# A change to a kernel

A Trainium2 kernel in raw Bass for eight cores. Each change is traced through the code before it is run; then its result is given, and at the end why.

## The inputs

The reference program's inputs, by name, type and shape, before any split over the cores:

~~~text
L0_attn_x: float32 [8, 1024, 256]
L0_attn_Wq_down: float32 [256, 1024]
L0_attn_Wk_down: float32 [256, 1024]
L0_attn_Wv_down: float32 [256, 1024]
L0_attn_Wq_up_c: float32 [64, 8]
L0_attn_Wq_up_e: float32 [64, 8]
L0_attn_Wk_up_c: float32 [64, 8]
L0_attn_Wk_up_e: float32 [64, 8]
L0_attn_Wv_up: float32 [64, 16]
L0_attn_Wc: float32 [256, 256]
L0_ffn_Win: float32 [256, 64]
L0_ffn_bin_: float32 [64]
L0_ffn_W1: float32 [64, 16]
L0_ffn_b1: float32 [64, 16]
L0_ffn_W2: float32 [64, 16]
L0_ffn_b2: float32 [64]
L0_ffn_Wout: float32 [64, 256]
L0_ffn_bout: float32 [256]
L0_c: float32 [8, 256]
L0_wmod: float32 [256, 1536]
L1_attn_W_in: float32 [1024, 256]
L1_attn_conv_w: float32 [512, 4]
L1_attn_conv_b: float32 [512]
L1_attn_A_log: float32 [16]
L1_attn_D: float32 [512]
L1_attn_W_x: float32 [96, 512]
L1_attn_W_dt: float32 [512, 64]
L1_attn_b_dt: float32 [512]
L1_attn_W_out: float32 [256, 512]
L1_ffn_W_exp: float32 [256, 1024]
L1_ffn_b_exp: float32 [1024]
L1_ffn_up_weights: float32 [10, 512, 2, 2]
L1_ffn_up_bias: float32 [1024]
L1_ffn_down_weights: float32 [10, 512, 2, 2]
L1_ffn_W_con: float32 [1024, 256]
L1_ffn_b_con: float32 [256]
L1_ffn_down_bias: float32 [256]
L1_c: float32 [8, 256]
L1_wmod: float32 [256, 1536]
~~~

## The kernel

This version passes the check below. Parts that the changes do not touch are left out, as marked.

~~~python
from contextlib import ExitStack
import concourse.bass as bass
from concourse import mybir
P = 128
ALU = mybir.AluOpType
ACT = mybir.ActivationFunctionType
F32 = mybir.dt.float32
BF16 = mybir.dt.bfloat16
I32 = mybir.dt.int32
AX_X = mybir.AxisListType.X
MASKED = -1e30
LN_EPS = 1e-5
HALF = 512
DONE = 10 ** 6
class Count:
    def __init__(self, sem, per, unit=1):
        self.sem, self.per, self.unit, self.made = sem, per, unit, 0
    def step(self, ins):
        self.made += 1
        ins.then_inc(self.sem, self.unit)
    def at(self, n):
        return n * self.unit
class After:
    def __init__(self, count, before):
        self.sem, self.step, self.count, self.before = count.sem, count.step, count, before
    def at(self, n):
        return self.count.at(self.before + n)
def adaln_kernel(nc, t):
    T, C = t["out"].shape
    H, L, DH, DE = 16, 64, 16, 8
    NT, CT, NH = T // P, C // P, T // HALF
    SCALE = float(DH) ** -0.5
    M, J = 64, 16
    DI, TAPS = t["L1_attn_conv_w"].shape
    R = t["L1_attn_W_dtT"].shape[0]
    S = t["L1_attn_A_log"].shape[0]
    DTL = DI // P
    F = t["L1_ffn_W_expT"].shape[0]
    FT = F // P
    LOW, HIGH = P.bit_length() - 1, FT.bit_length() - 1
    LOW_W = sum(FT * 2 ** (lv + 1) for lv in range(LOW))
# ... lines 42 to 53 stand in the diff
              for h in range(g * HG, (g + 1) * HG) for q in range(half * NT // NH, (half + 1) * NT // NH)
              for a in range(0, (q + 1) * P, HALF)]
    first_part = [min(n for n, part in enumerate(SPARTS) if part[0] == u) for u in range(len(UNITS))]
    parts_to = first_part[1:] + [len(SPARTS)]
# ... lines 58 to 73 stand in the diff
        return half * SECOND + M_UNIT[half] * g + M_PACE[half] * (n - first_part[u])
    def unit_time(u):
        return max_time(parts_to[u] - 1) + 0.6
# ... lines 77 to 87 stand in the diff
        sems = {}
        def ev(name):
            if name not in sems:
                sems[name] = ctx.enter_context(nc.semaphore(name))
            return sems[name]
        counts = []
        def count(name, per, unit=1):
            counts.append((name, Count(ev(name), per, unit)))
            return counts[-1][1]
        PS = ctx.enter_context(nc.psum_tensor("PS", [P, 8, 512], F32))
        ident = sb("ident", [P, P])
# ... lines 99 to 101 left out
        cos = sb("cos", [P, T])
# ... lines 103 to 109 left out
        w1, b1, w2 = (ffn0_rows[:, 2 + n * J:2 + (n + 1) * J] for n in range(3))
        w_out0 = ffn0_rows[:, 2 + 3 * J:]
        diag_w2 = sb("diag_w2", [P, J, P])
# ... lines 113 to 116 left out
        a_neg = sb("a_neg", [P, S])
# ... lines 118 to 133 left out
        X = sb("X", [P, NT, C])
# ... lines 135 to 137 left out
        mod_tile = sb("mod_tile", [P, 3, 2 * CT])
# ... lines 139 to 146 stand in the diff
        path_half = sb("path_half", [P, T // 2])
        xr_last = sb("xr_last", [P, DTL, TAPS - 1])
        h_last = sb("h_last", [P, S, DTL])
# ... lines 150 to 152 left out
        z_tiles = z_places + [sin[:, n * DI:(n + 1) * DI] for n in range(2)]
        scaled_t = [path_half[:, :], w_v[:, :, :].rearrange("p k c -> p (k c)")]
# ... lines 155 to 162 left out
        def part(at, cols, dt=F32, rows=P):
            words = cols if dt == F32 else cols // 2
            assert at + words <= ARENA, (at, words)
            v = arena[0:rows, at:at + words]
            return v if dt == F32 else v.bitcast(dt)
        at = 0
# ... lines 169 to 176 stand in the diff
        c_bc = path_half[:, :].rearrange("p (l k c) -> p l k c", l=2, k=CT)
# ... lines 178 to 189 left out
        V_COLS = NT * H * (DH + 1)
        v_flat = part(16384, V_COLS + 16)
        v_aug = v_flat[:, 0:V_COLS].rearrange("p (i h d) -> p i h d", i=NT, h=H)
        P_AT = 16384 + V_COLS + 16
        rope_e, rope_r, qk_rest, pieces = [], [], [], []
        for at in (8192, P_AT):
# ... lines 196 to 201 left out
        oT = part(P_AT + P_RING * HALF + NT * C, HALF)
        o_rec = recip[:, :, :].rearrange("p a i -> p (a i)").rearrange("p (i h) -> p i h", h=HG)
        def tiles_at(at, n):
            return [part(at + HALF * i, HALF) for i in range(n)]
# ... lines 206 to 213 left out
        def k_half0(g):
            return tiles_at(8192 + 1024 * g, 2)
        def k_half1(g):
            return tiles_at(12288 + 1024 * g, 2)
        sp_c = [k_half0(0), tiles_at(21504, 2)]
# ... lines 219 to 226 stand in the diff
        gl = [dt_t[0] + dtx[0], [v[:, d, :] for v in h_all for d in range(DTL)]]
        def state(n):
            return h_all[n // DTL % 2][:, n % DTL, :]
# ... lines 230 to 234 left out
            return x.rearrange("(i p) c -> p i c", p=P)[:, half_tiles(h), :]
# ... lines 236 to 242 stand in the diff
        norm_ready = count("norm_ready", 1)
# ... lines 244 to 256 left out
        piece3 = count("piece3", 4)
# ... lines 258 to 274 stand in the diff
            c = count(name, NH * per)
            return [After(c, h * per) for h in range(NH)]
        yT_psum, yT_ready = in_a_row("yT_psum", CT), in_a_row("yT_ready", CT)
# ... lines 278 to 280 left out
        g0_ready = in_a_row("g0_ready", 1)
        ffn0_psum, ffn0_added = in_a_row("ffn0_psum", 2), in_a_row("ffn0_added", 2)
# ... lines 283 to 290 stand in the diff
        dtx_ready = in_a_row("dtx_ready", DTL)
# ... lines 292 to 299 left out
        a_ready = count("a_ready", NH * TILES)
        u_ready = count("u_ready", NH * TILES)
        h_ready = count("h_ready", NH * TILES)
# ... lines 303 to 310 stand in the diff
        yg_ready = count("yg_ready", NT)
# ... lines 312 to 324 left out
        def whole(bank):
            return PS[:, bank, :]
# ... lines 327 to 330 left out
        def due(parts):
            return [[next(steps), steps] for steps in parts]
        def advance(parts, until):
            while True:
                first = min(parts, key=lambda part: part[0])
                if first[0] > until:
                    return
                first[0] = next(first[1], DONE)
        def place(h, p):
            return LATE + p if h else FRONT_AT + F_PACE * p
        def at_scan(n):
            return SCAN_AT + SCAN_STEP * n
# ... lines 343 to 346 left out
        def own_step(engine, eng, ins):
            o = own[engine]
            o.step(ins)
# ... lines 350 to 356 stand in the diff
                if PIECE_OF[m][i] == n:
                    rows = slice(ROWS * e + i, KROWS, 2 * ROWS)
# ... lines 359 to 363 left out
        def _(sp):
# ... lines 365 to 373 left out
            sp.dma_start(cos[:, :], t["cos"]).then_inc(ev("rope_loads"), 16)
# ... lines 375 to 379 left out
            sp.dma_start(ones_d, ones_row).then_inc(ev("ones_out"), 16)
# ... lines 381 to 387 left out
            def wait(c, n):
                sp.wait_ge(c.sem, c.at(n))
# ... lines 390 to 394 left out
            for e in range(2):
                wait(piece3, 3 + e)
# ... lines 397 to 409 stand in the diff
                wait(b_out[h], 1)
                for s in range(S):
# ... lines 412 to 425 left out
        def _(pool):
            pool.memset(ones_row, 1.0).then_inc(ev("ones_row_set"), 1)
            pool.memset(ones_f[:, :], 1.0).then_inc(ev("ones_f_set"), 1)
            pool.memset(ident[:, :], 0.0).then_inc(ev("made"), 1)
            pool.memset(mask_qk[:, :], 0.0).then_inc(ev("made"), 1)
            pool.memset(mask_kq[:, :], 0.0).then_inc(ev("made"), 1)
            pool.memset(slots[:, :, :], MASKED).then_inc(ev("made"), 1)
            pool.wait_ge(ev("made"), 4)
            pool.affine_select(out=ident[:, :], in_=ident[:, :], compare_op=ALU.not_equal, fill=1.0, base=0,
                               pattern=[[-1, P]], channel_multiplier=1).then_inc(ev("made"), 1)
            pool.affine_select(out=mask_qk[:, :], in_=mask_qk[:, :], compare_op=ALU.is_ge, fill=MASKED, base=0,
                               pattern=[[-1, P]], channel_multiplier=1).then_inc(ev("made"), 1)
# ... lines 438 to 440 left out
            pool.tensor_copy(identb[:, :], ident[:, :]).then_inc(ev("made"), 1)
# ... lines 442 to 495 left out
            def wait(c, n):
                pool.wait_ge(c.sem, c.at(n))
# ... lines 498 to 564 left out
            def steps(h):
                for d in range(DTL):
                    yield place(h, 74 + 3 * d)
                    wait(dt_corr[h], d + 1)
                    wait(dt_max[h], d + 1)
                    dt_sum[h].step(pool.tensor_tensor(dt_t[h][d], dt_t[h][d], sp_c[h][d % 2], ALU.add))
                for d in range(DTL):
                    yield place(h, 85 + 0.5 * d)
                    wait(dt_ln[h], d + 1)
                    wait(dt_sum[h], d + 1)
                    dt_ready[h].step(pool.tensor_tensor(dt_t[h][d], dt_t[h][d], sp_e[h][d], ALU.add))
                    wait(dt_ready[h], d + 1)
                    dtx_ready[h].step(pool.tensor_tensor(dtx[h][d], dt_t[h][d], xs[h][:, d, :], ALU.mult))
            def inputs():
                for n in range(NH * TILES):
                    yield at_scan(n) - 3
                    h, s, d = n // TILES, n // DTL, n % DTL
                    if n == 0:
                        wait(s_psum, CHUNKS)
                    if n % TILES < DTL:
                        wait(dtx_ready[h], d + 1)
                    wait(bb_in[s % 2], s // 2 + 1)
                    if n >= URING:
                        wait(h_ready, n - URING + 1)
                    u_ready.step(pool.tensor_tensor(u_r[n % URING], dtx[h][d], bb[s % 2], ALU.mult))
            def last_states():
                for s in range(S):
# ... lines 592 to 598 stand in the diff
            act.dma_start(z_first[:, 4, C:C + 3 * 48], t["up_blocks"]).then_inc(ev("bd_loads"), 16)
            act.wait_ge(ev("c_loaded"), 16)
            A(cT[:, :, :], cT[:, :, :], ACT.Silu).then_inc(ev("c_silu"), 1)
# ... lines 602 to 655 left out
            def wait(c, n):
                act.wait_ge(c.sem, c.at(n))
            def norm_odd(n, h):
                act.wait_ge(ev("mod_b_ready"), 2)
                wait(ln_ready[n][h], 1)
                for i in range(h * TH + 1, (h + 1) * TH, 2):
                    ln_odd[n][h].step(A(normal[n][:, i], X[:, i], ACT.Identity, bias=norm[:, 5, i:i + 1],
                                        scale=norm[:, 4, i:i + 1]))
            def norm_turned(n, h):
                l, kind = n // 2, (n % 2) * 2
# ... lines 666 to 669 left out
            def steps(h):
# ... lines 671 to 691 left out
                for d in range(DTL):
                    yield place(h, 53 + 3 * d)
                    wait(xr_psum[h], d + 1)
                    conv0[h].step(A(xs[h][:, d, :], whole(FRONT[h][d % 2]), ACT.Identity, bias=conv_b[:, d:d + 1],
                                    scale=conv_w[:, d, TAPS - 1:TAPS]))
# ... lines 697 to 700 left out
                yield place(h, 69)
                wait(xd_psum[h], 1)
# ... lines 703 to 710 stand in the diff
                    wait(dt_psum[h], d + 1)
                    dt_abs[h].step(A(e, psum, ACT.Abs, bias=b_dt[:, d:d + 1]))
                    dt_max[h].step(A(dt_t[h][d], psum, ACT.Relu, bias=b_dt[:, d:d + 1]))
                    wait(dt_abs[h], d + 1)
                    dt_exp[h].step(A(e, e, ACT.Exp, scale=-1.0))
                yield place(h, 84)
# ... lines 717 to 728 stand in the diff
                    z_kept.step(A(z_tiles[h * TH + i], whole(FRONT[h][i % 2]), ACT.Copy))
            def probabilities():
                for n in range(CHUNKS):
                    yield chunk_time(n) + 0.6
                    wait(s_psum, n + 1)
                    if n >= P_RING:
                        wait(pv_done, n - P_RING + 1)
                    p_ready.step(A(pT[n % P_RING], whole(S_BANKS[n % 2]), ACT.Exp, scale=SCALE))
            def state_rates():
                yield UP_AT + 10
                act.wait_ge(ev("ssm_loads"), 16 * SSM_LOADS)
                A(a_neg[:, :], a_neg[:, :], ACT.Exp).then_inc(ev("a_exp"), 1)
                act.wait_ge(ev("a_exp"), 1)
# ... lines 742 to 765 stand in the diff
                for i in range(h * TH, (h + 1) * TH):
# ... lines 767 to 792 left out
        def _(dve):
            V = nc.vector
            def own_(ins):
                own_step("dve", dve, ins)
# ... lines 797 to 877 left out
            def wait(c, n):
                dve.wait_ge(c.sem, c.at(n))
# ... lines 880 to 930 left out
            third_piece(3)
# ... lines 932 to 988 stand in the diff
                    wait(psum, p + 1)
                    added.step(V.tensor_tensor(X[:, rows, :], source[:, rows, :], pair(FRONT[h][p]), ALU.add))
# ... lines 991 to 1002 left out
            def steps(h):
# ... lines 1004 to 1008 left out
                wait(r0_used[h], J)
# ... lines 1010 to 1014 left out
                for d in range(DTL):
# ... lines 1016 to 1020 left out
                    for j in range(1, TAPS):
                        tap = conv_w[:, d, TAPS - 1 - j:TAPS - j]
                        ins = V.scalar_tensor_tensor(out=x[:, j:], in0=xr[:, 0:HALF - j], scalar=tap, in1=x[:, j:],
                                                     op0=ALU.mult, op1=ALU.add)
                        if h:
                            ins = V.scalar_tensor_tensor(out=x[:, 0:j], in0=xr_last[:, d, TAPS - 1 - j:], scalar=tap,
# ... lines 1027 to 1029 left out
                    if h == 0:
                        ins = V.tensor_copy(xr_last[:, d, :], xr[:, HALF - TAPS + 1:])
# ... lines 1032 to 1036 left out
                for d in range(DTL):
# ... lines 1038 to 1040 left out
                    if d >= 2:
                        wait(dt_sum[h], d - 1)
                    own_(V.tensor_scalar(c, e, 1.0, -1.0, ALU.add, ALU.add))
                    dt_corr[h].step(V.tensor_tensor(c, e, c, ALU.subtract))
            def scans():
                for n in range(NH * TILES):
                    yield at_scan(n)
                    h, at = divmod(n, TILES)
                    wait(a_ready, n + 1)
                    wait(u_ready, n + 1)
                    if n >= HRING:
                        done = (n - HRING) // DTL + 1
                        wait(h_T, done * TH)
# ... lines 1054 to 1060 stand in the diff
                    for j, i in enumerate(ADDED):
                        yield at_scan((s + 1) * DTL + 1 + i) + 0.1
# ... lines 1063 to 1073 stand in the diff
                    yield after_scan(h, 3 + i) + 0.3
                    n = h * TH + i
# ... lines 1076 to 1092 stand in the diff
                yield after_scan(h, 11.5)
# ... lines 1094 to 1097 left out
            def down_weights():
                for r in range(FT // 2):
                    yield END + 2.0 + r
# ... lines 1101 to 1107 stand in the diff
        def _(pe):
            mm, tr = nc.tensor.matmul, nc.tensor.transpose
# ... lines 1110 to 1115 left out
            pe.wait_ge(ev("made"), MADE)
# ... lines 1117 to 1147 left out
            def wait(c, n):
                pe.wait_ge(c.sem, c.at(n))
# ... lines 1150 to 1206 left out
            def last_weights():
                for r in range(FT // 2):
                    yield END + 1.0 + r
                    if r == 0:
                        pe.wait_ge(ev("up_levels"), HIGH * CT)
                        pe.wait_ge(ev("down_levels"), HIGH * CT)
                        wait(p_ready, CHUNKS)
                    else:
                        pe.wait_ge(ev("w_exp_ready"), r)
                        wait(w_con_ready, r)
                    k, f0 = r // 2, (r % 2) * 4
                    for f in range(4):
                        last = tr(PS[:, S_BANKS[0], f * P:(f + 1) * P], w_rows[:, k, f0 + f, :], ident[:, :])
                    last.then_inc(ev("up_T"), 1)
                    for f in (2 * r, 2 * r + 1):
                        last = mm(PS[:, S_BANKS[1], (f % 2) * C:(f % 2 + 1) * C], path[:, f, :], w_con[:, f, :],
                                  start=True, stop=True)
                    last.then_inc(ev("down_psum"), 1)
# ... lines 1225 to 1230 left out
            def q_tile(rows, h, q):
# ... lines 1232 to 1247 stand in the diff
                    if diag:
                        last = mm(PS[:, bank, z - a - P:z - a], identb[:, :], mask_qk[:, :], start=False, stop=True)
                    smax_psum.step(last)
            def maxima_turned():
# ... lines 1252 to 1263 stand in the diff
                        wait(p_ready, n - 1)
                    for hh in range(HG):
# ... lines 1266 to 1271 left out
            def times_v():
                for n, (u, q, k) in enumerate(CHUNK_OF):
# ... lines 1274 to 1294 stand in the diff
                    wait((ln_even, ln_odd)[i % 2][n][h], (i - h * TH) // 2 + 1)
                    for k in range(CT):
# ... lines 1297 to 1311 stand in the diff
                    pe.wait_ge(ev("w_exp_ready"), FT // 2)
                    wait(w_con_ready, FT // 2)
# ... lines 1314 to 1330 left out
                if h == 0:
                    pe.wait_ge(ev("ffn0_loads"), 16 * 3)
                    pe.wait_ge(ev("diag_ready"), 1)
# ... lines 1334 to 1348 left out
                for i in range(TH):
                    rows, out = slice(M * (i // 2), M * (i // 2) + M), PS[:, FRONT[h][i // 2], (i % 2) * C:(i % 2 + 1) * C]
# ... lines 1351 to 1374 left out
                for d in range(DTL):
# ... lines 1376 to 1380 left out
                    if d >= 2:
                        wait(dt_max[h], d - 1)
                    dt_psum[h].step(mm(whole(FRONT[h][d % 2]), w_dt[:, d * P:(d + 1) * P], x_rows[h][0:R, :],
                                       start=True, stop=True))
                    if d == 0:
                        wait(conv_done[h], DTL)
                        for i in range(TH):
# ... lines 1388 to 1403 stand in the diff
                    for k in range(CT):
                        last = mm(whole(FRONT[h][i % 2]), hT[:, k, r * P:(r + 1) * P], w_in1[:, k, DI:2 * DI],
                                  start=(k == 0), stop=(k == CT - 1))
                    z_psum.step(last)
            def turned_states():
                for s in range(NH * S):
                    for i in range(TH):
                        yield at_scan((s + 1) * DTL + i) + 0.1
                        n = s * TH + i
                        if n == 0:
# ... lines 1414 to 1421 stand in the diff
                            wait(h_ready, s * DTL + d + 1)
# ... lines 1423 to 1441 stand in the diff
                    yield after_scan(h, 4 + i) + 0.5
                    if i < TH:
                        n = h * TH + i
                        wait(yg_ready, n + 1)
# ... lines 1446 to 1476 left out
                for i in range(TH):
                    yield after_scan(h, 39 + 4 * i)
                    wait(f_ready[h], FT)
# ... lines 1480 to 1482 left out
                    mm(out, ones_f[:, :], bias_out1[0:1, :], start=True, stop=False)
                    for f in range(FT):
# ... lines 1485 to 1491 stand in the diff
CORES = 8
# ... lines 1493 to 1527 left out
def kernel(**inputs):
# ... lines 1529 to 1554 left out
    rows = [np.asarray(inputs[f"L0_ffn_{n}"]) for n in ("bin_", "b2", "W1", "b1", "W2", "Wout")]
    rows = np.concatenate([r.reshape(r.shape[0], -1) for r in rows], axis=1)
# ... lines 1557 to 1559 left out
    L, DE = up[0][0].shape
# ... lines 1561 to 1572 left out
    T, DE = x.shape[1], 8
    inv = (1.0 / np.float32(10000.0) ** (np.arange(0, DE, 2, dtype=np.float32) / np.float32(DE))).astype(np.float32)
    angle = (np.arange(T, dtype=np.float32)[:, None] * inv[None, :]).astype(np.float32)
    rows = np.repeat(np.concatenate([angle, angle], axis=1).T, 16, axis=0)
# ... lines 1577 to 1582 left out
~~~

## The check

Each version is built for the chip and then run in the instruction-level simulator with its race detector on. The run must end, and the outputs must be finite and agree with the reference within bounds. A version can fail by a data race, a semaphore race, a deadlock, NaN or inf, wrong values, a read of memory that it has not written, or a refusal by the build. The simulator fills memory that was never written with NaN and refuses most reads of bytes that still belong to an earlier tile.

## Change 1, to the kernel above

~~~diff
--- before.py
+++ after.py
@@ -42,12 +42,13 @@
     PIECES = 3
     PIECE_OF = ((0, 0, 0, 1, 1, 2), (0, 1, 2, 0, 1, 0))
     KROWS = len(PIECE_OF[0]) * DH
-    NEAR = KROWS + PIECES
+    NEG_PIECES = 2
+    NEAR = KROWS + NEG_PIECES
     HG = 4
     UNITS = [(g, half) for half in range(NH) for g in range(H // HG)]
     CHUNK_OF = [(u, q, k) for u, (g, half) in enumerate(UNITS) for q in range(half * NT // NH, (half + 1) * NT // NH)
                 for k in range(q + 1)]
-    CHUNKS, P_RING, S_BANKS, O_BANKS, M_BANKS = len(CHUNK_OF), 8, (0, 1), (2, 3), (4, 5)
+    CHUNKS, P_RING, S_BANKS, O_BANK, M_BANKS = len(CHUNK_OF), 8, (0, 1), 2, (3, 4, 5)
     ends = [n for n, (u, q, k) in enumerate(CHUNK_OF) if k == q and q % 4 == 3]
     begun = [0] + [end + 1 for end in ends[:-1]]
     SPARTS = [(u, h, q, a, min(a + HALF, (q + 1) * P)) for u, (g, half) in enumerate(UNITS)
@@ -58,16 +59,16 @@
     ROWS_OF = HG * NT // NH
     MADE, SSM_LOADS = 8, 9
     TILES = S * DTL
-    HRING, URING, A_BANKS, TURN_BANKS = 2 * DTL, 4, (4, 5), (6, 7)
-    SUMMED, SUM_BANKS = (1, 3), (2, 3)
+    HRING, URING, A_BANKS, TURN_BANKS = 2 * DTL, 4, (2, 3, 4, 5), (6, 7)
+    SCALED = (1, 3)
     XR = R + 2 * S
     TH, QU = NT // NH, HALF // 2
-    ADDED = [i for i in range(TH) if i not in SUMMED]
+    ADDED = [i for i in range(TH) if i not in SCALED]
     FRONT, LAST_BANKS = ((6, 7), (0, 1)), ((0, 1), (4, 5))
     LN_BANKS = {1: FRONT, 2: FRONT, 3: ((0, 1), (6, 7))}
     F_BANKS, DOWN_BANKS = ((0, 1), (0, 1, 2, 3)), ((0, 1), (4, 5, 6, 7))
-    M_PACE, M_UNIT, SECOND = (0.47, 0.95), (10.0, 33.0), 40.0
-    C_PACE, LAG = (0.9, 1.2), 2.4
+    M_PACE, M_UNIT, SECOND = (0.48, 0.93), (9.2, 33.0), 38.0
+    C_PACE, C_FIRST, LAG = (0.85, 1.27), (12.5, 64.0), 2.4
     def max_time(n):
         u = SPARTS[n][0]
         g, half = UNITS[u]
@@ -77,11 +78,24 @@
     def chunk_time(n):
         u = CHUNK_OF[n][0]
         g, half = UNITS[u]
-        return half * SECOND + M_UNIT[half] * (g + half) + (5.0 if half else 13.0) + C_PACE[half] * (n - begun[u])
-    VALUES_AT, UP_AT, W2_AT = 1.0, 34.0, 41.0
+        return C_FIRST[half] + M_UNIT[half] * g + C_PACE[half] * (n - begun[u])
+    def out_time(u):
+        return chunk_time(ends[u]) + LAG + 1.0
+    VALUES_AT, UP_AT = 1.0, 34.0
     END = chunk_time(CHUNKS - 1)
-    FRONT_AT, F_PACE, LATE = 56.0, 1.5, END + 5.0
+    FRONT_AT, F_PACE, LATE = 54.0, 1.47, END + 5.0
     SCAN_AT, SCAN_STEP = END + 3.0, 1.60
+    m_order = sorted([(max_time(n), 0, n) for n in range(len(SPARTS))]
+                     + [(unit_time(u) + 0.9, 1, u) for u in range(len(UNITS))]
+                     + [(out_time(u) + 2.0, 2, u) for u in range(len(UNITS))])
+    slot_of = {(kind, n): k for k, (at, kind, n) in enumerate(m_order)}
+    def slot_time(kind, n):
+        return m_order[slot_of[kind, n]][0]
+    def fill_time(kind, n):
+        k = slot_of[kind, n]
+        return m_order[k][0] - 1.5 if k < len(M_BANKS) else m_order[k - len(M_BANKS)][0] + 0.6
+    def slot_bank(kind, n):
+        return M_BANKS[slot_of[kind, n] % len(M_BANKS)]
     with ExitStack() as ctx:
         def sb(name, shape, dt=F32):
             return ctx.enter_context(nc.sbuf_tensor(name, shape, dt))
@@ -139,8 +153,7 @@
         norm = sb("norm", [P, 6, NT])
         slots = sb("slots", [P, H * NT, 2])
         negm = sb("negm", [P, ROWS_OF])
-        n_rest = sb("n_rest", [ROWS_OF, P])
-        n_pieces = sb("n_pieces", [ROWS_OF, PIECES, P], BF16)
+        n_pieces = sb("n_pieces", [ROWS_OF, NEG_PIECES, P], BF16)
         ones_f = sb("ones_f", [1, P])
         recip = sb("recip", [P, 2, NT])
         c_t = sb("c_t", [P, NT, S])
@@ -169,8 +182,8 @@
         wT = [part(at + 8 * C * m, 8 * C).rearrange("p (k c) -> p k c", k=8) for m in range(2)]
         at += 2 * 8 * C
         wT.append(w_in1[:, :, :].rearrange("p k n -> p (k n)").rearrange("p (k c) -> p k c", k=8))
-        ones_row = part(at, 384, BF16)
-        at += 192
+        ones_row = part(at, 2 * P, BF16)
+        at += P
         def flat(tile):
             return tile[:, :, :].rearrange("p a n -> p (a n)")
         wmod = ((flat(X)[:, 0:6 * C], flat(w_con)[:, 0:6 * C]), (flat(w_exp)[:, 0:6 * C], low_w[:, 0:6 * C]))
@@ -219,8 +232,8 @@
         x_rows = [part(25232, HALF, rows=XR), part(22672, HALF, rows=XR)]
         dt_t = [q_half1(0) + k_half1(0), tiles_at(0, DTL)]
         dtx = [q_half1(1) + k_half1(1), tiles_at(2048, DTL)]
-        y_s = [k_half0(1), tiles_at(23184, 1) + tiles_at(24720, 1)]
-        bb = k_half0(2)
+        y_s = [k_half0(1) + k_half0(2), tiles_at(23184, 1) + tiles_at(24720, 2) + tiles_at(21504, 1)]
+        bb = [cos[:, n * HALF:(n + 1) * HALF] for n in range(2)]
         u_r = q_half1(2) + k_half0(3)
         h_all = [part(at, DTL * HALF).rearrange("p (d t) -> p d t", d=DTL) for at in (14336, 7168)]
         yg, ygT = tiles_at(19456, 2), [v.rearrange("p (d t) -> p d t", d=DTL) for v in tiles_at(20480, 2)]
@@ -236,7 +249,7 @@
         def dram(name, shape, dt=F32):
             return nc.dram_tensor(name, shape, dt, kind="Internal").ap()
         b_d = dram("b_d", (S, T))
-        ones_d = dram("ones_d", (P, 384), BF16)
+        ones_d = dram("ones_d", (P, NH * NEG_PIECES * 64), BF16)
         x_loaded = [count(f"x_loaded_{h}", 1, 16) for h in range(NH)]
         x_stored = [count(f"x_stored_{n}", 1, 16) for n in range(NT // 2)]
         own = {"dve": count("dve_own", None), "pool": count("pool_own", None)}
@@ -258,17 +271,15 @@
         stacks_in = [count(f"stacks_in_{h}", 4 * len(PIECE_OF[0]) + (h == 0), 16) for h in range(NH)]
         k_ones_in = count("k_ones_in", 1, 16)
         smax_psum = count("smax_psum", len(SPARTS))
-        smax_read = count("smax_read", len(SPARTS))
+        m_read = count("m_read", len(m_order))
         negm_ready = count("negm_ready", len(UNITS))
         negm_T = count("negm_T", len(UNITS))
-        negm_split = count("negm_split", len(UNITS))
-        negm_in = count("negm_in", PIECES * len(UNITS), 16)
+        negm_in = count("negm_in", NEG_PIECES * len(UNITS), 16)
         s_psum = count("s_psum", CHUNKS)
         p_ready = count("p_ready", CHUNKS)
         pv_done = count("pv_done", CHUNKS)
         oT_ready = count("oT_ready", NH * H // HG)
         o_psum = count("o_psum", NH * H // HG)
-        o_read = count("o_read", NH * H // HG)
         gated = count("gated", 3)
         w_con_ready = count("w_con_ready", FT // 2)
         def in_a_row(name, per):
@@ -283,8 +294,7 @@
         xr_psum, conv0, conv_done = in_a_row("xr_psum", DTL), in_a_row("conv0", DTL), in_a_row("conv_done", DTL)
         xs_ready, xd_psum, x_rows_ready = in_a_row("xs_ready", DTL), in_a_row("xd_psum", 1), in_a_row("x_rows_ready", 1)
         c_psum, c_ready = in_a_row("c_psum", 1), in_a_row("c_ready", 1)
-        d_psum, d_read = in_a_row("d_psum", len(ADDED)), in_a_row("d_read", len(ADDED))
-        d_summed = in_a_row("d_summed", len(SUMMED))
+        d_psum, d_read = in_a_row("d_psum", TH), in_a_row("d_read", TH)
         res_psum, x_added = in_a_row("res_psum", 2 * TH), in_a_row("x_added", 2 * TH)
         dt_psum, dt_max, dt_abs, dt_exp = (in_a_row(f"dt_{n}", DTL) for n in ("psum", "max", "abs", "exp"))
         dt_ln, dt_corr, dt_sum, dt_ready = (in_a_row(f"dt_{n}", DTL) for n in ("ln", "corr", "sum", "ready"))
@@ -303,8 +313,8 @@
         h_T = count("h_T", NH * S * TH)
         h_kept = count("h_kept", S)
         y_added = count("y_added", NH * S * len(ADDED))
-        y_scaled = count("y_scaled", NH * S * len(SUMMED))
-        y_summed = count("y_summed", NH * S * len(SUMMED))
+        y_scaled = count("y_scaled", NH * S * len(SCALED))
+        y_summed = count("y_summed", NH * S * len(SCALED))
         z_psum = count("z_psum", NT)
         z_kept = count("z_kept", NT)
         z_ready = count("z_ready", NT)
@@ -350,7 +360,7 @@
             eng.wait_ge(o.sem, o.at(o.made))
         ROWS = len(PIECE_OF[0])
         def ones_of(half):
-            return ones_d.rearrange("a c -> (a c)").rearrange("(a n x) -> a n x", a=NH, n=PIECES)[half]
+            return ones_d.rearrange("a c -> (a c)").rearrange("(a n x) -> a n x", a=NH, n=NEG_PIECES)[half]
         def stack_piece(queue, m, n, e, half):
             stack = (q_st, k_st)[m]
             for i in range(ROWS):
@@ -397,13 +407,13 @@
                 for n in range(PIECES):
                     stack_piece(sp, 1, n, e, 0)
             for u, (g, half) in enumerate(UNITS):
-                wait(negm_split, u + 1)
-                for n in range(PIECES):
+                wait(m_read, slot_of[1, u] + 1)
+                for n in range(NEG_PIECES):
                     row = KROWS + n
                     negm_in.step(sp.dma_start(
                         q_st[row:row + 1, half, g * HG:(g + 1) * HG].rearrange("n h t -> n (h t)"),
                         n_pieces[:, n, :]))
-            wait(s_psum, begun[-1])
+            wait(w_con_ready, FT // 2)
             for h in range(NH):
                 wait(x_rows_ready[h], 1)
                 b_out[h].step(sp.dma_start(b_d[:, half_cols(h)], x_rows[h][R:R + S, :]))
@@ -592,7 +602,18 @@
                     yield at_scan((s + 1) * DTL) + 0.3
                     wait(h_ready, (s + 1) * DTL)
                     h_kept.step(pool.tensor_copy(h_last[:, s, :], h_all[s % 2][:, :, HALF - 1]))
-            advance(due([steps(h) for h in range(NH)] + [inputs(), last_states()]), DONE - 1)
+            def summed_states():
+                for s in range(NH * S):
+                    for j, i in enumerate(SCALED):
+                        yield at_scan((s + 1) * DTL + 3 + i) + 0.2
+                        h, m = s // S, s * len(SCALED) + j
+                        wait(y_scaled, m + 1)
+                        if s % S == 0:
+                            wait(d_read[h], i + 1)
+                        else:
+                            wait(y_summed, m - len(SCALED) + 1)
+                        y_summed.step(pool.tensor_tensor(y_s[h][i], y_s[h][i], scaled_t[j], ALU.add))
+            advance(due([steps(h) for h in range(NH)] + [inputs(), last_states(), summed_states()]), DONE - 1)
         @block.scalar
         def _(act):
             A = nc.scalar.activation
@@ -703,8 +724,7 @@
                 x_rows_ready[h].step(A(x_rows[h], PS[0:XR, FRONT[h][0], :], ACT.Copy))
                 if h:
                     wait(dtx_ready[0], DTL)
-                    wait(d_psum[0], len(ADDED))
-                    wait(d_summed[0], len(SUMMED))
+                    wait(d_psum[0], TH)
                 for d in range(DTL):
                     yield place(h, 71 + 3 * d)
                     psum, e = whole(FRONT[h][d % 2]), sp_e[h][d]
@@ -717,12 +737,14 @@
                 for d in range(DTL):
                     wait(dt_corr[h], d + 1)
                     dt_ln[h].step(A(sp_e[h][d], sp_e[h][d], ACT.Ln, bias=1.0))
-                for n in range(len(ADDED)):
-                    yield place(h, 84.5 + 2 * n)
-                    wait(d_psum[h], n + 1)
-                    d_read[h].step(A(y_s[h][n], whole(FRONT[h][n % 2]), ACT.Copy))
                 for i in range(TH):
-                    yield place(h, 88 + 2 * i)
+                    yield place(h, 84.5 + 1.5 * i)
+                    wait(d_psum[h], i + 1)
+                    if i == TH - 1:
+                        wait(dt_sum[h], DTL)
+                    d_read[h].step(A(y_s[h][i], whole(FRONT[h][i % 2]), ACT.Copy))
+                for i in range(TH):
+                    yield place(h, 90.5 + 1.5 * i)
                     wait(z_psum, h * TH + i + 1)
                     if h == 0 and i == 0:
                         act.wait_ge(ev("down_levels"), HIGH * CT)
@@ -742,24 +764,24 @@
                 A(a_neg[:, :], a_neg[:, :], ACT.Copy, scale=-1.0).then_inc(ev("a_exp"), 1)
             def decays():
                 for n in range(NH * TILES):
-                    yield at_scan(n) - 2
+                    yield at_scan(n) - 4.5
                     h, s, d = n // TILES, n % TILES // DTL, n % DTL
                     if n == 0:
-                        wait(smax_read, len(SPARTS))
+                        wait(m_read, len(m_order))
                         act.wait_ge(ev("a_exp"), 2)
-                    if n >= 2:
-                        wait(h_ready, n - 1)
+                    if n >= len(A_BANKS):
+                        wait(h_ready, n - len(A_BANKS) + 1)
                     if s == 0:
                         wait(dt_ready[h], d + 1)
-                    a_ready.step(A(whole(A_BANKS[n % 2]), dt_t[h][d], ACT.Exp, scale=a_neg[:, s:s + 1]))
+                    a_ready.step(A(whole(A_BANKS[n % len(A_BANKS)]), dt_t[h][d], ACT.Exp, scale=a_neg[:, s:s + 1]))
             def scaled_states():
                 for s in range(NH * S):
-                    for j, i in enumerate(SUMMED):
+                    for j, i in enumerate(SCALED):
                         yield at_scan((s + 1) * DTL + 1 + i)
-                        h, m = s // S, s * len(SUMMED) + j
+                        h, m = s // S, s * len(SCALED) + j
                         wait(h_T, s * TH + i + 1)
                         if s:
-                            wait(y_summed, m - len(SUMMED) + 1)
+                            wait(y_summed, m - len(SCALED) + 1)
                         y_scaled.step(A(scaled_t[j], whole(TURN_BANKS[i % 2]), ACT.Copy,
                                         scale=c_t[:, h * TH + i, s % S:s % S + 1]))
             def tail(h):
@@ -932,57 +954,50 @@
             later_modulations()
             clamp_gates()
             wait(piece3, 4)
-            def spread_w2():
-                dve.wait_ge(ev("made"), MADE)
-                dve.wait_ge(ev("ffn0_loads"), 16 * 3)
-                for j in range(J):
-                    last = V.tensor_scalar(diag_w2[:, j], ident[:, :], w2[:, j:j + 1], None, ALU.mult)
-                last.then_inc(ev("diag_ready"), 1)
+            dve.wait_ge(ev("made"), MADE)
+            dve.wait_ge(ev("ffn0_loads"), 16 * 3)
+            for j in range(J):
+                last = V.tensor_scalar(diag_w2[:, j], ident[:, :], w2[:, j:j + 1], None, ALU.mult)
+            last.then_inc(ev("diag_ready"), 1)
             begins(dve, "attend")
             def row_maxima():
                 for n, (u, h, q, a, z) in enumerate(SPARTS):
                     yield max_time(n)
                     wait(smax_psum, n + 1)
                     row = u * ROWS_OF + h % HG * TH + q % TH
-                    smax_read.step(V.tensor_reduce(slots[:, row, a // HALF:a // HALF + 1],
-                                                   PS[:, M_BANKS[n % 2], 0:z - a], AX_X, ALU.max))
+                    m_read.step(V.tensor_reduce(slots[:, row, a // HALF:a // HALF + 1],
+                                                PS[:, slot_bank(0, n), 0:z - a], AX_X, ALU.max))
             def split_maxima():
                 for u in range(len(UNITS)):
                     yield unit_time(u)
-                    wait(smax_read, parts_to[u])
+                    wait(m_read, slot_of[0, parts_to[u] - 1] + 1)
                     negm_ready.step(V.tensor_reduce(negm[:, :], slots[:, u * ROWS_OF:(u + 1) * ROWS_OF, :],
                                                     AX_X, ALU.max, negate=True))
-                    yield unit_time(u) + 1.2
+                    yield slot_time(1, u)
                     wait(negm_T, u + 1)
                     if u:
-                        wait(negm_in, PIECES * u)
-                    rows = PS[0:ROWS_OF, M_BANKS[1], 0:P]
+                        wait(negm_in, NEG_PIECES * u)
+                    rows = PS[0:ROWS_OF, slot_bank(1, u), 0:P]
                     own_(V.tensor_copy(n_pieces[:, 0], rows))
-                    own_(V.tensor_tensor(n_rest[:, :], rows, n_pieces[:, 0], ALU.subtract))
-                    own_(V.tensor_copy(n_pieces[:, 1], n_rest[:, :]))
-                    negm_split.step(V.tensor_tensor(n_pieces[:, 2], n_rest[:, :], n_pieces[:, 1], ALU.subtract))
+                    m_read.step(V.tensor_tensor(n_pieces[:, 1], rows, n_pieces[:, 0], ALU.subtract))
             def outputs():
                 for u, (g, half) in enumerate(UNITS):
-                    at = chunk_time(ends[u]) + LAG + 1.0
-                    yield at
+                    yield out_time(u)
                     wait(pv_done, ends[u] + 1)
                     if u:
                         wait(o_psum, u)
                     else:
                         wait(stacks_in[1], 4 * ROWS)
-                    oT_ready.step(V.tensor_copy(oT, whole(O_BANKS[u % 2])))
-                    yield at + 2.0
+                    oT_ready.step(V.tensor_copy(oT, whole(O_BANK)))
+                    yield slot_time(2, u)
                     wait(o_psum, u + 1)
-                    o = whole(O_BANKS[u % 2]).rearrange("p (i h d) -> p i h d", i=4, h=HG)
+                    o = whole(slot_bank(2, u)).rearrange("p (i h d) -> p i h d", i=4, h=HG)
                     own_(V.reciprocal(o_rec, o[:, :, :, DH]))
                     for i in range(4):
                         ins = V.tensor_tensor(
                             y_at[:, 4 * half + i, g * HG * DH:(g + 1) * HG * DH].rearrange("p (h d) -> p h d", h=HG),
                             o[:, i, :, 0:DH], o_rec[:, i, :].unsqueeze(2).broadcast_to([P, HG, DH]), ALU.mult)
-                    o_read.step(ins)
-            def w2_diagonals():
-                yield W2_AT
-                spread_w2()
+                    m_read.step(ins)
             def residuals(h, psum, added, source):
                 for p in range(2):
                     rows = slice(h * TH + 2 * p, h * TH + 2 * p + 2)
@@ -1054,7 +1069,7 @@
                         if done <= S:
                             wait(h_kept, done)
                     first = h_last[:, at // DTL, at % DTL:at % DTL + 1] if h else 0.0
-                    h_ready.step(V.tensor_tensor_scan(state(n), whole(A_BANKS[n % 2]), u_r[n % URING], first,
+                    h_ready.step(V.tensor_tensor_scan(state(n), whole(A_BANKS[n % len(A_BANKS)]), u_r[n % URING], first,
                                                       ALU.mult, ALU.add))
             def added_states():
                 for s in range(NH * S):
@@ -1063,11 +1078,11 @@
                         h, m = s // S, s * len(ADDED) + j
                         wait(h_T, s * TH + i + 1)
                         if s % S == 0:
-                            wait(d_read[h], j + 1)
+                            wait(d_read[h], i + 1)
                         else:
                             wait(y_added, m - len(ADDED) + 1)
-                        y_added.step(V.scalar_tensor_tensor(out=y_s[h][j], in0=whole(TURN_BANKS[i % 2]),
-                                                            scalar=c_t[:, h * TH + i, s % S:s % S + 1], in1=y_s[h][j],
+                        y_added.step(V.scalar_tensor_tensor(out=y_s[h][i], in0=whole(TURN_BANKS[i % 2]),
+                                                            scalar=c_t[:, h * TH + i, s % S:s % S + 1], in1=y_s[h][i],
                                                             op0=ALU.mult, op1=ALU.add))
             def tail(h):
                 for i in range(TH):
@@ -1076,17 +1091,13 @@
                     if n == 0:
                         wait(dt_ready[1], DTL)
                     wait(z_ready, n + 1)
-                    if i in SUMMED:
-                        j = SUMMED.index(i)
-                        wait(y_summed, ((h + 1) * S - 1) * len(SUMMED) + j + 1)
-                        y = whole(SUM_BANKS[j])
+                    if i in SCALED:
+                        wait(y_summed, ((h + 1) * S - 1) * len(SCALED) + SCALED.index(i) + 1)
                     else:
-                        j = ADDED.index(i)
-                        wait(y_added, ((h + 1) * S - 1) * len(ADDED) + j + 1)
-                        y = y_s[h][j]
+                        wait(y_added, ((h + 1) * S - 1) * len(ADDED) + ADDED.index(i) + 1)
                     if n >= 2:
                         wait(ygT_psum, n - 1)
-                    yg_ready.step(V.tensor_tensor(yg[i % 2], y, z_tiles[n], ALU.mult))
+                    yg_ready.step(V.tensor_tensor(yg[i % 2], y_s[h][i], z_tiles[n], ALU.mult))
                 for i in range(TH):
                     yield after_scan(h, 7 + i)
                     add_residuals(h, 0, i, LAST_BANKS[h][1])
@@ -1101,7 +1112,7 @@
                     dve.wait_ge(ev("down_psum"), r + 1)
                     w_con_ready.step(V.tensor_tensor(w_con[:, 2 * r:2 * r + 2, :], pair(S_BANKS[1]),
                                                      gates[:, 3:4, :].broadcast_to([P, 2, C]), ALU.mult))
-            advance(due([row_maxima(), split_maxima(), outputs(), w2_diagonals(), down_weights()]
+            advance(due([row_maxima(), split_maxima(), outputs(), down_weights()]
                         + [steps(h) for h in range(NH)] + [scans(), added_states()] + [tail(h) for h in range(NH)]),
                     DONE - 1)
         @block.tensor
@@ -1232,16 +1243,12 @@
                 return q_st[0:rows, q // TH, h, q % TH * P:(q % TH + 1) * P]
             def scores_for_max():
                 for n, (u, h, q, a, z) in enumerate(SPARTS):
-                    yield max_time(n) - 0.8
+                    yield fill_time(0, n)
                     if n == first_part[HG]:
                         wait(stacks_in[1], 4 * ROWS)
-                    if n in first_part and u:
-                        wait(smax_read, n - 1)
-                    elif n - 1 in first_part and u:
-                        wait(negm_split, u)
-                    elif n >= 2:
-                        wait(smax_read, n - 1)
-                    bank = M_BANKS[n % 2]
+                    k, bank = slot_of[0, n], slot_bank(0, n)
+                    if k >= len(M_BANKS):
+                        wait(m_read, k - len(M_BANKS) + 1)
                     diag = z == (q + 1) * P
                     last = mm(PS[:, bank, 0:z - a], q_tile(KROWS, h, q), k_st[0:KROWS, a // HALF, h, 0:z - a],
                               start=True, stop=not diag)
@@ -1252,12 +1259,13 @@
                 for u in range(len(UNITS)):
                     yield unit_time(u) + 0.4
                     wait(negm_ready, u + 1)
-                    negm_T.step(tr(PS[0:ROWS_OF, M_BANKS[1], 0:P], negm[:, :], ident[:, :]))
+                    wait(m_read, slot_of[1, u] - len(M_BANKS) + 1)
+                    negm_T.step(tr(PS[0:ROWS_OF, slot_bank(1, u), 0:P], negm[:, :], ident[:, :]))
             def scores():
                 for n, (u, q, k) in enumerate(CHUNK_OF):
                     yield chunk_time(n)
                     if n in begun:
-                        wait(negm_in, PIECES * (u + 1))
+                        wait(negm_in, NEG_PIECES * (u + 1))
                         if u == HG:
                             wait(k_ones_in, 1)
                     if n >= 2:
@@ -1274,21 +1282,22 @@
                     yield chunk_time(n) + LAG
                     if n == 0:
                         wait(v_ready, NT)
-                    if n in begun and u >= 2:
-                        wait(o_read, u - 1)
+                    if n in begun and u:
+                        wait(oT_ready, u)
                     wait(p_ready, n + 1)
                     for hh in range(HG):
                         v, r = (k * H + UNITS[u][0] * HG + hh) * (DH + 1), 32 * hh
-                        last = mm(PS[r:r + 32, O_BANKS[u % 2], (q % 4) * P:(q % 4 + 1) * P], v_flat[:, v:v + 32],
+                        last = mm(PS[r:r + 32, O_BANK, (q % 4) * P:(q % 4 + 1) * P], v_flat[:, v:v + 32],
                                   pT[n % P_RING][:, hh * P:(hh + 1) * P], start=(k == 0), stop=(k == q),
                                   tile_position=(0, r))
                     pv_done.step(last)
             def outputs_turned():
                 for u in range(len(UNITS)):
-                    yield chunk_time(ends[u]) + LAG + 2.0
+                    yield out_time(u) + 1.0
                     wait(oT_ready, u + 1)
+                    wait(m_read, slot_of[2, u] - len(M_BANKS) + 1)
                     for i in range(4):
-                        last = tr(PS[:, O_BANKS[u % 2], i * P:(i + 1) * P], oT[:, i * P:(i + 1) * P], ident[:, :])
+                        last = tr(PS[:, slot_bank(2, u), i * P:(i + 1) * P], oT[:, i * P:(i + 1) * P], ident[:, :])
                     o_psum.step(last)
             def norm_half(n, h):
                 for i in range(h * TH, (h + 1) * TH):
@@ -1297,15 +1306,15 @@
                         last = tr(PS[:, LN_BANKS[n][h][k], (i - h * TH) * P:(i - h * TH + 1) * P],
                                   normal[n][:, i, k * P:(k + 1) * P], ident[:, :])
                 ln_xT[n][h].step(last)
-            def d_times_x(out, h, i, alone):
+            def d_times_x(out, h, i):
                 for d in range(DTL):
                     last = mm(out[:, d * P:(d + 1) * P], xs[h][:, d, i * P:(i + 1) * P], d_all[:, d * P:(d + 1) * P],
-                              start=alone, stop=alone)
+                              start=True, stop=True)
                 return last
             def steps(h):
                 cols = half_cols(h)
                 yield place(h, 1)
-                wait(o_read, HG * (h + 1))
+                wait(m_read, slot_of[2, HG * (h + 1) - 1] + 1)
                 if h == 0:
                     pe.wait_ge(ev("up_copied"), FT // 2 + 1)
                 else:
@@ -1388,16 +1397,19 @@
                             last = tr(PS[:, FRONT[h][1], i * 2 * S:(i + 1) * 2 * S], x_rows[h][R:XR, i * P:(i + 1) * P],
                                       ident[R:XR, R:XR])
                         c_psum[h].step(last)
-                for n, i in enumerate(ADDED):
-                    yield place(h, 83 + 2 * n)
-                    if h == 0 and n == 0:
+                for i in range(TH):
+                    yield place(h, 83 + 1.5 * i)
+                    if h == 0 and i == 0:
                         pe.wait_ge(ev("diag_d_ready"), 1)
-                    wait(dt_max[h], DTL - 1 + n)
-                    d_psum[h].step(d_times_x(whole(FRONT[h][n % 2]), h, i, True))
+                    if i < 2:
+                        wait(dt_max[h], DTL - 1 + i)
+                    else:
+                        wait(d_read[h], i - 1)
+                    d_psum[h].step(d_times_x(whole(FRONT[h][i % 2]), h, i))
                 for i in range(TH):
-                    yield place(h, 87 + 2 * i)
+                    yield place(h, 89 + 1.5 * i)
                     if i < 2:
-                        wait(d_read[h], i + 1)
+                        wait(d_read[h], TH - 1 + i)
                     else:
                         wait(z_kept, h * TH + i - 1)
                     r = h * TH + i
@@ -1414,8 +1426,8 @@
                             wait(z_kept, TH)
                         if n >= 2:
                             before, was = divmod(n - 2, TH)
-                            if was in SUMMED:
-                                wait(y_scaled, before * len(SUMMED) + SUMMED.index(was) + 1)
+                            if was in SCALED:
+                                wait(y_scaled, before * len(SCALED) + SCALED.index(was) + 1)
                             else:
                                 wait(y_added, before * len(ADDED) + ADDED.index(was) + 1)
                         for d in range(DTL):
@@ -1423,19 +1435,6 @@
                             last = tr(PS[:, TURN_BANKS[i % 2], d * P:(d + 1) * P],
                                       state(s * DTL + d)[:, i * P:(i + 1) * P], ident[:, :])
                         h_T.step(last)
-            def summed_states():
-                for s in range(NH * S):
-                    for j, i in enumerate(SUMMED):
-                        yield at_scan((s + 1) * DTL + 2 + i) + 0.2
-                        h, m, bank = s // S, s * len(SUMMED) + j, whole(SUM_BANKS[j])
-                        wait(y_scaled, m + 1)
-                        if s == 0:
-                            wait(o_read, len(UNITS))
-                        elif s == S:
-                            wait(yg_ready, i + 1)
-                        y_summed.step(mm(bank, ident[:, :], scaled_t[j], start=(s % S == 0), stop=(s % S == S - 1)))
-                        if s % S == 0:
-                            d_summed[h].step(d_times_x(bank, h, i, False))
             def tail(h):
                 turn_bank, out_bank = LAST_BANKS[h]
                 for i in range(TH + 2):
@@ -1485,7 +1484,7 @@
                         last = mm(out, gl[h][f][:, i * P:(i + 1) * P], w_con[:, f, :], start=False, stop=(f == FT - 1))
                     res_psum[h].step(last)
             advance(due([values(), up_products(), scores_for_max(), maxima_turned(), scores(), times_v(), outputs_turned(),
-                         last_weights()] + [steps(h) for h in range(NH)] + [turned_states(), summed_states()]
+                         last_weights()] + [steps(h) for h in range(NH)] + [turned_states()]
                         + [tail(h) for h in range(NH)]), DONE - 1)
         wrong = {n: c.made for n, c in counts if c.per is not None and c.made != c.per}
         assert not wrong, wrong
~~~

### Trace

1. The hunks, in order.
 - Setup: `NEG_PIECES = 2`, NEAR becomes 98, one O_BANK (2), M_BANKS (3, 4, 5), A_BANKS (2, 3, 4, 5), SUMMED renamed SCALED, new paces, and a slot table `m_order`.
 - SBUF: `n_rest` goes, `n_pieces` shrinks, `ones_row` is 256 bf16 columns, `y_s` has four tiles per half, `bb` moves into `cos`.
 - Counts: `smax_read`, `negm_split` and `o_read` merge into `m_read`; `d_psum` and `d_read` are TH per half; `d_summed` goes.
 - SP: `negm_in` waits on `m_read`; the wait before the B loads becomes `wait(w_con_ready, FT // 2)`.
 - Pool gains `summed_states`.
 - ACT: four `d_read` copies, decays over four banks.
 - DVE: slots, a two-piece split, `w2` done early, `y_s[h][i]` indexing.
 - PE: slot waits, `d_times_x` with start=True and stop=True, and no `summed_states`.

2. Shapes. `FRONT` uses pairs, and `d_times_x` writes `d * P` columns for DTL d; `dt_t[0] = q_half1(0) + k_half1(0)` gives DTL = 4. `last_weights` fills bank 1 with two blocks of C, so C = 256 and CT = 2. It uses `k, f0 = r // 2, (r % 2) * 4` for r in `range(FT // 2)`; covering k = 0 and 1 takes r = 0..3, so FT = 8. `gl[0] = dt_t[0] + dtx[0]` has eight tiles, indexed by f in range(FT), which agrees. Also NT = 8, NH = 2, TH = 4.

3. Ones. `ones_d` is (128, 2 * 2 * 64 = 256), or 32768 elements; `ones_of` divides by a = 2 and n = 2 to x = 8192 = 16 heads * 512. `ones_row` as 2 * P bf16 takes 128 words and `at += P` advances 128. The shapes close.

4. Slots. Kinds 0, 1 and 2 sort by time. DVE yields at `max_time(n)`, `slot_time(1, u)` and `slot_time(2, u)`, and its generators are listed in the same kind order, so the k-th `m_read` increment belongs to slot k. Unit 0 has 16 score parts (4 heads, 4 q, one span each), so slot_of[1, 0] is at least 16 and `slot_of[1, u] - 3 + 1` is positive. Can a bank be refilled before its read? A fill of slot k waits for `m_read` of k - 2, which is the increment of slot k - 3, the bank's previous user. Closed for `scores_for_max`, `maxima_turned` and `outputs_turned`.

5. O_BANK. PV of unit u >= 1 waits `oT_ready` u, the DVE copy out of bank 2. The transposes go to a slot bank. A_BANKS include bank 2; decay 0 waits `m_read` for len(m_order), and the last output slot's increment comes after the last oT copy through `o_psum`. Decay n >= 4 waits `h_ready` n - 3, the scan that read bank n % 4. Closed.

6. Split. `n_pieces[:, 0]` is bf16 of the maxima; `n_pieces[:, 1]` is the rest, rounded to bf16. The first write is followed by `own_`, whose step waits on its own semaphore. SP waits `slot_of[1, u] + 1`, which is the increment on the second piece. Two pieces leave an error of roughly 2^-16 relative; it shifts a whole row and, if the normaliser comes from the same P (the `DH` column of v), it cancels. Closed.

7. D terms. PE `d_psum` i = 0, 1 wait `dt_max` 3 and 4; i = 2, 3 wait `d_read` 1 and 2, the copies out of the same banks. z products i = 0, 1 wait `d_read` 3 and 4, which emptied FRONT banks 0 and 1. `y_s[1][3]` is at 21504, which is `sp_c[1][0]`; ACT has `if i == TH - 1: wait(dt_sum[h], DTL)`, after Pool's last read of it. Each start=True matmul writes its own column block and nothing accumulates, so the cleared bits do no harm.

8. Pool `summed_states`. m = 2s + j. It waits `y_scaled` m + 1, then `d_read[h]` i + 1 when s % S is 0, otherwise `y_summed` m - 1 (the previous addition into the same tile). ACT overwrites `scaled_t[j]` only after `y_summed` m - 1. All operands are SBUF, legal for GpSimd. Closed.

9. `bb` in `cos`. The rope code that reads `cos` and the list `z_places` are left out, so their overlap with `cos` cannot be settled. The printed guard is SP's new wait, followed next.

10. Who supplies `w_con_ready`? Only `down_weights` on DVE:
 `for r in range(FT // 2): yield END + 2.0 + r`, then `w_con_ready.step(...)`.
 With FT = 8 the trips are at END + 2, + 3, + 4, + 5, and the count reaches FT // 2 = 4 only on the trip at END + 5.
 SP now stops at `wait(w_con_ready, FT // 2)` before `for h in range(NH)`, hence before every `b_out` DMA and before the loop `for s in range(S)` behind `wait(b_out[h], 1)`. The body of that loop is left out; it stands in SP's block behind `b_out`, which writes B to `b_d`, so it is where `bb` is loaded.

11. Does DVE reach the trip at END + 5 without those loads? `advance` emits the generator with the smallest time first. `scans` n = 0 yields `at_scan(0)` = SCAN_AT = END + 3.0. Down trip 0 (END + 2) comes earlier. Trip 1 (END + 3) ties and is listed first; a rounding difference could only put it later. Scan 0 therefore comes before trip 2 (END + 4) and trip 3 (END + 5). Scan 0 does `wait(a_ready, 1)` and `wait(u_ready, 1)`. DVE's stream is in order, so nothing behind that wait is issued.

12. Who supplies `u_ready` 1? Pool's `inputs()`, n = 0: `wait(bb_in[s % 2], s // 2 + 1)`, that is `bb_in[0]` >= 1, before `u_ready.step(...)`. `bb_in[0]` needs the SP load, which needs SP past `w_con_ready` 4. At that point DVE has made at most 2. The cycle is: DVE scan 0 -> `u_ready` 1 (Pool) -> `bb_in[0]` 1 (SP) -> `w_con_ready` 4 (DVE trips 2 and 3, behind scan 0).

13. Can something break the cycle? `w_con_ready` is built with per = FT // 2 and the final assertion compares it with `made`, so no unseen step adds to it. The wait it replaces, `s_psum` begun[-1], comes from PE's score products, which precede END and do not depend on scan 0. Were FT 4, both trips could precede the scan, but step 2 fixes FT at 8. Trips would also have to precede END + 3 in any case, and the paces change END for both generators alike.

14. Removed blocks. `d_summed` and the PE `summed_states` go together with their waits; ACT's `wait(d_psum[0], TH)` replaces the pair. The early `w2` loop keeps its waits on `made` and `ffn0_loads`, both supplied by early setup work and loads. No earlier fault appears.

15. Weighing. The bank slots, the D copies and the Pool additions close. The SP wait closes a loop of three waits on every schedule, because it follows from stream order alone. An overlap of `cos` with an unseen buffer would matter only later. The forecast is that the run stops with DVE at scan 0, Pool at `bb_in[0]` and SP at `w_con_ready` 4: a deadlock.

Verdict before the run: it deadlocks (chance of passing: 5 in 100).

### Result

The version deadlocked.

~~~text
DeadlockException: Deadlock detected!
simulate(): machine quiescent with 7 timeline(s) still parked — deadlock:
  Core 0: PE waits for SP, SP waits for DVE, DVE waits for PE.
  Core 0: PE is stuck at I-5317 (EventSemaphore, just before kernel.py:1275): negm_in (Sem130) is 128 and must be >= 160. SP I-115 (DMACopy, kernel.py:413) would add 16, but SP is stuck at it; 7 more instructions would add to it.
  Core 0: SP is stuck at I-115 (DMACopy, kernel.py:413): m_read (Sem127) is 103 and must be >= 105. DVE I-2886 (TensorReduce, kernel.py:968) would add 1, but DVE is stuck at it; 104 more instructions would add to it.
  Core 0: DVE is stuck at I-2886 (TensorReduce, kernel.py:968): smax_psum (Sem126) is 95 and must be >= 96. PE I-5324 (Matmult, kernel.py:1256) would add 1, but comes 6 instructions after I-5317, where PE is stuck; 96 more instructions would add to it.
  Core 0: ACT is stuck at I-1370 (EventSemaphore, just before kernel.py:758): s_psum (Sem131) is 40 and must be >= 41. PE I-5321 (Matmult, kernel.py:1275) would add 1, but comes 4 instructions after I-5317, where PE is stuck; 103 more instructions would add to it.
  Core 0: PL is stuck at I-510 (EventSemaphore, just before kernel.py:580): dt_corr (Sem166) is 0 and must be >= 1. DVE I-3221 (TensorTensor, kernel.py:1059) would add 1, but comes 184 instructions after I-2886, where DVE is stuck; 7 more instructions would add to it.
~~~

## Trying a fix

PE's `scores` for unit 4 needs `negm_in` 160 = 2 * 5 * 16. SP owes it after `m_read` 105, but DVE has made 103 and waits for `smax_psum` 96, behind PE. Part 95 ends unit 4: `max_time` is 38 + 31 * 0.93 = 66.83 and the split slot is 68.33, yet `C_FIRST[1]` starts the chunks at 64. They must start after the slot; 72 keeps the old spacing to `FRONT_AT` work.
The same slip follows: decay 0, at END - 1.5, needs every `m_read`, the last at END + 5.4 behind the final probabilities, and scan 0, at END + 3, precedes that read and the `w_con_ready` trips of steps 10 to 12. `SCAN_AT` must clear them; `LATE` moves equally. The new guard stays, since `cos` likely holds live data.

~~~diff
--- before.py
+++ after.py
@@ -69,5 +69,5 @@
     F_BANKS, DOWN_BANKS = ((0, 1), (0, 1, 2, 3)), ((0, 1), (4, 5, 6, 7))
     M_PACE, M_UNIT, SECOND = (0.48, 0.93), (9.2, 33.0), 38.0
-    C_PACE, C_FIRST, LAG = (0.85, 1.27), (12.5, 64.0), 2.4
+    C_PACE, C_FIRST, LAG = (0.85, 1.27), (12.5, 72.0), 2.4
     def max_time(n):
         u = SPARTS[n][0]
@@ -84,6 +84,6 @@
     VALUES_AT, UP_AT = 1.0, 34.0
     END = chunk_time(CHUNKS - 1)
-    FRONT_AT, F_PACE, LATE = 54.0, 1.47, END + 5.0
-    SCAN_AT, SCAN_STEP = END + 3.0, 1.60
+    FRONT_AT, F_PACE, LATE = 54.0, 1.47, END + 13.0
+    SCAN_AT, SCAN_STEP = END + 11.0, 1.60
     m_order = sorted([(max_time(n), 0, n) for n in range(len(SPARTS))]
                      + [(unit_time(u) + 0.9, 1, u) for u in range(len(UNITS))]
~~~

Unit 4's scores now follow slot 68.33, and the later units keep the same 33.0 spacing. Decay 0 moves to END + 6.5 and scan 0 to END + 11, past the last output read at END + 5.4 and the last weight trip at END + 5. Counts and space are unchanged. The risks are left-out lines with fixed times, and an overlap of `cos` or the new `y_s` tiles that the early stop hid; the visible orders close. Chance of passing: 77 in 100.

The patched version passed the check.

The run confirms that the three lines suffice together; no run tested one alone, and it was not run on a chip. The patch cures the order by placement and keeps the guard. Its price is in placement: unit 4's scores and all after them are placed 8 later, scans and `LATE` 8 more. No printed line needs all of the move of `LATE`. That `cos` holds live data was a guess at left-out lines. Two statements about 72 need correcting. It does not keep the old spacing to `FRONT_AT`: the old distance was 78 - 56 = 22, the failing one 64 - 54 = 10, and the patched one is 72 - 54 = 18. Nor must the chunks follow slot 68.33, which is a place on DVE's stream: on PE's they need only follow the turn at 67.83.

## Why change 1 failed

PE takes its generators in time order, and its stream runs in order. So a unit's scores must be placed after the PE work that they wait for through DVE and SP, among it the products that fill that unit's maxima, and the turn. The reads and the split run on DVE, and the wait on `negm_in` covers them. The rule comes from the code, and the first message bears it out.

In the failing version part 95's product is placed at `max_time(92)` + 0.6 = 64.64 and the unit's turn at 67.83, both behind the unit's first chunk at 64. Part 94, at 63.71, is ahead. Units 5 to 7 have the same misorder, 67.83 + 33g against 64 + 33g (not run). Before the change unit 4's split came at 71.25 and its chunks at 78.

ACT and DVE obey the same rule at the end: decay 0 and scan 0 must follow what they wait for on their own streams (recounted, not run alone). Before, decay 0 stood at END + 1, behind the last probabilities at END + 0.6, and of DVE's bank reads it asked only for `smax_read`.

A chip would hang too (not run): the Trainium skill on debugging hangs names unsatisfiable semaphore waits as a cause.

The trace in hindsight. The deadlock was reached by a wrong cause. Steps 10 to 12 decided it, on `w_con_ready`; SP never gets there.

Step 14, "No earlier fault appears", is false: unit 4's scores at 64.0 precede part 95's product at 64.64. Step 15, "the run stops with DVE at scan 0, Pool at `bb_in[0]` and SP at `w_con_ready` 4", is false: DVE stops at `smax_psum` 96, Pool at `dt_corr` 1, SP at `m_read` 105. Step 15 also says that the loop closes "on every schedule"; that is false beyond this version's placement times, for the patched version keeps the SP wait and passes. Step 4 tested bank reuse and never the place of these fills against `scores()`.

Step 5 called decay 0's wait "Closed" without placing it: at END - 1.5 it stands ahead of the last probabilities on ACT, which its own `m_read` count needs.

The traced cycle looks real as a later fault (not run alone), though step 10 guessed the `bb` loads from left-out lines. The patched version lacks it: `SCAN_AT` is END + 11, after the last trip at END + 5. In step 9 the layout of `cos` stays unseen, though the check reported no race on it.

To carry over. When a change moves the placement times of generators merged into one in-order stream, compute for each unit the time of every wait and of the work on that same stream which feeds it through other engines, the last part and the turn included.
